# A change to a kernel

A Trainium2 kernel in Tile. Each change is traced through the code before it is run; then its result is given, and at the end why.

## The inputs

From the reference program:

~~~python
kernel_name = 'mk_conv_preact_d2_conv_nchw16_601811'
def setup_inputs(seed: int = 0):
    np.random.seed(seed)
    _w = jnp.asarray
    def _rec_inputs():
        import jax
        import jax.numpy as jnp
        _gk = jax.random.key(seed)
        x = -0.0003929 + 0.9999 * jax.random.normal(jax.random.fold_in(_gk, 1), (16, 16, 256, 256), jnp.float32)
        return x
    x = _rec_inputs()
    def _L0_conv_setup():
        import jax, jax.numpy as jnp
        import numpy as np
        K_SIZE = 3
        PAD = K_SIZE // 2
        def _diag_L(n, k):
            half = k // 2
            d = np.zeros(n, dtype=np.float32)
            d[:half] = 1.0
            d[n - half:] = 1.0
            if 2 * half < k:
                d[half] = 1.0
            return d
        def _circular_pad(w, H, W, k, p):
            w = jnp.roll(jnp.pad(jnp.flip(w, -1), ((0, 0), (0, 0), (0, 0), (0, W - k))), -p, axis=-1)
            w = jnp.roll(jnp.pad(jnp.flip(w, -2), ((0, 0), (0, 0), (0, H - k), (0, 0))), -p, axis=-2)
            return w
        key = jax.random.key(seed)
        kx, kw = jax.random.split(key)
        x = jax.random.normal(kx, (16, 16, 256, 256), dtype=jnp.float32)
        weight = jax.random.normal(kw, (16, 16, 3, 3), dtype=jnp.float32) * (2.0 / (16 * 9)) ** 0.5
        return {'x': x, 'weight': weight}
    _L0_conv_all = _L0_conv_setup()
    _L0_conv_in = {k: v for k, v in _L0_conv_all.items() if k in ('weight', )}
    del _L0_conv_all
    def _L1_conv_setup():
        import jax, jax.numpy as jnp
        import numpy as np
        TWO_PI = 2.0 * np.pi
        def _fftfreq(n, d):
            k = (jnp.arange(n) + n // 2) % n - n // 2
            return k.astype(jnp.float32) / (n * d)
        key = jax.random.key(seed)
        ks = jax.random.split(key, 7)
        B, Cin, Cout, Ny, Nx, M1, M2 = (16, 16, 16, 256, 256, 4, 4)
        scale = 1.0 / (Cin * Cout)
        def crand(k, shape):
            kr, ki = jax.random.split(k)
            return (scale * jax.random.uniform(kr, shape) + 1j * scale * jax.random.uniform(ki, shape)).astype(jnp.complex64)
        x = jax.random.normal(ks[0], (B, Cin, Ny, Nx), dtype=jnp.float32)
        ty = jnp.arange(Ny, dtype=jnp.float32).reshape(1, Ny)
        tx = jnp.arange(Nx, dtype=jnp.float32).reshape(1, Nx)
        weights_pole1 = crand(ks[1], (Cin, Cout, M1))
        weights_pole2 = crand(ks[2], (Cin, Cout, M2))
        weights_residue = crand(ks[3], (Cin, Cout, M1, M2))
        return {'x': x, 'ty': ty, 'tx': tx, 'weights_pole1': weights_pole1, 'weights_pole2': weights_pole2, 'weights_residue': weights_residue}
    _L1_conv_all = _L1_conv_setup()
    _L1_conv_in = {k: v for k, v in _L1_conv_all.items() if k in ('ty', 'tx', 'weights_pole1', 'weights_pole2', 'weights_residue', )}
    del _L1_conv_all
    return {
        "x": x,
        "L0_conv_weight": _L0_conv_in["weight"],
        "L1_conv_ty": _L1_conv_in["ty"],
        "L1_conv_tx": _L1_conv_in["tx"],
        "L1_conv_weights_pole1": _L1_conv_in["weights_pole1"],
        "L1_conv_weights_pole2": _L1_conv_in["weights_pole2"],
        "L1_conv_weights_residue": _L1_conv_in["weights_residue"],
    }
~~~

## The kernel

This version passes the check below. Parts that the changes do not touch are left out, as marked.

~~~python
from contextlib import ExitStack
import numpy as np
import concourse.bass as bass
import concourse.tile as tile
from concourse import mybir
from concourse.masks import make_identity
from concourse._compat import with_exitstack
FP = mybir.dt.float32
AF = mybir.ActivationFunctionType
ALU = mybir.AluOpType
AX = mybir.AxisListType
PSUM = bass.MemoryType.PSUM
DRAM = bass.MemoryType.DRAM
C = 16
N = 256
P = 128
NT = 43
NPAIR = 22
NFY = 129
PAD = 1024
PI = float(np.pi)
@with_exitstack
def conv_then_laplace_kernel(ctx: ExitStack, tc: tile.TileContext, a: dict, out: bass.AP):
    nc = tc.nc
    x = a["x"]
    B = x.shape[0]
    SB = 4 * B
    cp = ctx.enter_context(tc.tile_pool(name="const", bufs=1))
    dp = ctx.enter_context(tc.tile_pool(name="scratch", bufs=1, space=DRAM))
    def const(name, shape, src=None):
        t = cp.tile(shape, FP, name=name, tag=name)
        nc.sync.dma_start(out=t, in_=a[name] if src is None else src)
        return t
    tabs = cp.tile([P, 2, 2, N], FP, name="tabs", tag="tabs")
    nc.sync.dma_start(out=tabs[:, 0], in_=a["tab_cos"].rearrange("(h p) n -> p h n", p=P))
# ... lines 36 to 39 left out
    ident = cp.tile([P, P], FP, name="ident", tag="ident")
    make_identity(nc, ident)
    o2 = cp.tile([P, B, 2, 64], FP, name="o2", tag="o2")
    vD = [dp.tile([N, C, N], FP, name=f"vD{b}", tag=f"vD{b}") for b in range(B)]
    x1D = dp.tile([32, N * B * P + PAD], FP, name="x1D", tag="x1D")
    x1nD = dp.tile([N, B, 32], FP, name="x1nD", tag="x1nD")
    wD = dp.tile([2, P, B, C * N + 64], FP, name="wD", tag="wD")
    cD = dp.tile([P, 2, C, N], FP, name="cD", tag="cD")
    eD = dp.tile([2, P, C, N], FP, name="eD", tag="eD")
    def omega(o, k, d):
        nc.vector.tensor_scalar(o, k, d, 2.0 * PI, ALU.mult, ALU.mult)
    step = cp.tile([P, 2, 2], FP, name="step", tag="step")
    nc.sync.dma_start(out=step[:, 0], in_=a["ty"][:, 0:2].to_broadcast([P, 2]))
    nc.sync.dma_start(out=step[:, 1], in_=a["tx"][:, 0:2].to_broadcast([P, 2]))
    rd = cp.tile([P, 2], FP, name="rd", tag="rd")
    nc.vector.tensor_tensor(rd, step[:, :, 1], step[:, :, 0], ALU.subtract)
    nc.vector.tensor_scalar(rd, rd, float(N), None, ALU.mult)
    nc.vector.reciprocal(rd, rd)
# ... lines 58 to 60 left out
    tp = ptab.enter_context(tc.tile_pool(name="tables", bufs=1))
    vmr = tp.tile([P, 2, B, C], FP, name="vmr", tag="vmr")
    hat = [tp.tile([P, 2, C, P], FP, name=f"hat{j}", tag=f"hat{j}") for j in range(2)]
    coef = [tp.tile([P, C, C, 4, 2], FP, name=f"coef{j}", tag=f"coef{j}") for j in range(2)]
    p1 = ExitStack()
    wp = p1.enter_context(tc.tile_pool(name="conv_w", bufs=1))
    xp = p1.enter_context(tc.tile_pool(name="xt", bufs=2))
    vp = p1.enter_context(tc.tile_pool(name="vt", bufs=2))
    sp = p1.enter_context(tc.tile_pool(name="stats", bufs=2))
    sw = p1.enter_context(tc.tile_pool(name="setup", bufs=1))
    pc = p1.enter_context(tc.tile_pool(name="p_conv", bufs=4, space=PSUM))
    pst = p1.enter_context(tc.tile_pool(name="p_stat", bufs=2, space=PSUM))
    psu = p1.enter_context(tc.tile_pool(name="p_setup", bufs=2, space=PSUM))
    def load1(name, shape):
        t = wp.tile(shape, FP, name=name, tag=name)
        nc.sync.dma_start(out=t, in_=a[name])
        return t
    wband = load1("wband", [P, 3, 96])
    imask = load1("imask", [P, 96])
    g128 = load1("g128", [P, P])
    g96 = load1("g96", [96, 96])
    m16 = load1("m16", [96, C])
    wt1 = load1("wt1", [P, 2, NPAIR, 2])
    wt2 = load1("wt2", [96, 2, NPAIR, 2])
    ones = wp.tile([96, P], FP, name="ones", tag="ones")
    nc.vector.memset(ones, 1.0)
    def sqrt_eps(sd, var, eps, tmp):
        nc.vector.tensor_scalar(var, var, eps, None, ALU.add)
        nc.scalar.activation(sd, var, AF.Sqrt)
        nc.vector.reciprocal(tmp, sd)
        nc.vector.tensor_tensor(tmp, tmp, var, ALU.mult)
        nc.vector.tensor_tensor(sd, sd, tmp, ALU.add)
        nc.vector.tensor_scalar(sd, sd, 0.5, None, ALU.mult)
    def group_sums(st, n, wt, gmat, tag):
        f = st.rearrange("p t (h s) -> p t h s", s=3)
        mean, m2 = f[:, :, :, 1], f[:, :, :, 2]
        tmp = sp.tile([P, NPAIR, 2], FP, name=f"tmp{tag}", tag=f"tmp{tag}")[:n]
        dev = sp.tile([P, NPAIR, 2], FP, name=f"dev{tag}", tag=f"dev{tag}")[:n]
        s = sp.tile([P, 4], FP, name=f"sum{tag}", tag=f"sum{tag}")[:n]
        nc.vector.tensor_tensor(tmp, mean, wt[:, 0], ALU.mult)
        nc.vector.tensor_reduce(s[:, 0:1], tmp, AX.XY, ALU.add)
        ps = pst.tile([P, 32], FP, name="ps_stat", tag="ps_stat")
        nc.tensor.matmul(ps[:n, 0:1], lhsT=gmat, rhs=s[:, 0:1], start=True, stop=True)
        nc.vector.tensor_copy(s[:, 1:2], ps[:n, 0:1])
        nc.vector.tensor_scalar(dev, mean, s[:, 1:2], None, ALU.subtract)
        nc.vector.tensor_tensor(dev, dev, dev, ALU.mult)
        nc.vector.tensor_tensor(dev, dev, wt[:, 0], ALU.mult)
        nc.vector.tensor_tensor(tmp, m2, wt[:, 1], ALU.mult)
        nc.vector.tensor_tensor(tmp, tmp, dev, ALU.add)
        nc.vector.tensor_reduce(s[:, 2:3], tmp, AX.XY, ALU.add)
        return s
    def load_x(b):
        t = xp.tile([P, NT, N + 2], FP, name="xt", tag="xt")
        st = sp.tile([P, NPAIR, 6], FP, name="xst", tag="xst")
        for yi in range(8):
            eng = (nc.sync, nc.gpsimd)[yi % 2]
            t0 = 1 if yi == 0 else 0
            r0 = 6 * t0 - 1 + yi
            rows = slice(16 * yi, 16 * yi + 16)
            eng.dma_start(out=t[rows, t0 : NT - 1, 1 : N + 1], in_=x[b, :, r0 : 6 * 41 + yi : 6, :])
            r = (249 + yi) % N
            eng.dma_start(out=t[rows, NT - 1, 1 : N + 1], in_=x[b, :, r, :])
            if yi == 0:
                eng.dma_start(out=t[rows, 0, 1 : N + 1], in_=x[b, :, N - 1, :])
        for j in range(NPAIR):
            nc.vector.bn_stats(st[:, j, :], t[:, 2 * j : min(2 * j + 2, NT), 1 : N + 1])
        s = group_sums(st, P, wt1, g128, "x")
        ps = pst.tile([P, 32], FP, name="ps_stat", tag="ps_stat")
        nc.tensor.matmul(ps[:, 0:1], lhsT=g128, rhs=s[:, 2:3], start=True, stop=True)
        q = sp.tile([P, 8], FP, name="xq", tag="xq")
        var, sd, tmp, r, nb = (q[:, j : j + 1] for j in range(5))
        nc.vector.tensor_copy(var, ps[:, 0:1])
        sqrt_eps(sd, var, 1e-5, tmp)
        nc.vector.reciprocal(r, sd)
        nc.vector.tensor_scalar(nb, s[:, 1:2], r, -1.0, ALU.mult, ALU.mult)
        wc = sp.tile([P, 96], FP, name="wc", tag="wc")
        nc.vector.scalar_tensor_tensor(wc, imask, sd, wband[:, 1, :], ALU.mult, ALU.add)
        for t0 in range(0, NT, 11):
            ts = slice(t0, min(t0 + 11, NT))
            nc.scalar.activation(
                t[:, ts, 1 : N + 1], t[:, ts, 1 : N + 1], AF.Identity, bias=nb, scale=r
            )
            nc.gpsimd.tensor_copy(t[:, ts, 0:1], t[:, ts, N : N + 1])
            nc.gpsimd.tensor_copy(t[:, ts, N + 1 : N + 2], t[:, ts, 1:2])
        return t, wc, s
    def conv(b, loaded):
        t, wc, s = loaded
        mean = s[0:96, 1:2]
        st = sp.tile([P, NPAIR, 6], FP, name="vst", tag="vst")[:96]
        for t0 in range(0, NT, 8):
            n = min(8, NT - t0)
            vt = vp.tile([96, 8, N], FP, name="vt", tag="vt")
            for j in range(0, n, 2):
                m = min(2, n - j)
                ps = pc.tile([96, 2, N], FP, name="ps_conv", tag="ps_conv")
                for tap in (0, 1, 2):
                    nc.tensor.matmul(
                        ps[:, :m],
                        lhsT=wc if tap == 1 else wband[:, tap, :],
                        rhs=t[:, t0 + j : t0 + j + m, 2 - tap : 2 - tap + N],
                        start=tap == 0,
                        stop=tap == 2,
                    )
                nc.scalar.activation(vt[:, j : j + m], ps[:, :m], AF.Identity, bias=mean)
                nc.vector.bn_stats(st[:, (t0 + j) // 2, :], vt[:, j : j + m])
            if t0 + n < NT:
                n_full = n
            else:
                n_full = n - 1
                last = vD[b][N - 6 : N].rearrange("yo c x -> (yo c) x")
                nc.sync.dma_start(out=last[32:96], in_=vt[32:96, n - 1])
            nc.sync.dma_start(
                out=vD[b][6 * t0 : 6 * (t0 + n_full)].rearrange("(t yo) c x -> (yo c) t x", yo=6),
                in_=vt[:, :n_full],
            )
        return st
    def v_stats(b, st):
        s = group_sums(st, 96, wt2, g96, "v")
        r = sp.tile([96, 2, C], FP, name="vrhs", tag="vrhs")
        nc.vector.tensor_scalar(r[:, 0], m16, s[:, 0:1], None, ALU.mult)
        nc.vector.tensor_scalar(r[:, 1], m16, s[:, 2:3], None, ALU.mult)
        ps = pst.tile([P, 32], FP, name="ps_stat", tag="ps_stat")
        nc.tensor.matmul(ps, lhsT=ones, rhs=r.rearrange("p s c -> p (s c)"), start=True, stop=True)
        q = sp.tile([P, 4, C], FP, name="vq", tag="vq")
        mean, var, sd, tmp = (q[:, j] for j in range(4))
        nc.vector.tensor_copy(q[:, 0:2].rearrange("p s c -> p (s c)"), ps)
        sqrt_eps(sd, var, 1e-5, tmp)
        nc.vector.reciprocal(vmr[:, 0, b], sd)
        nc.vector.tensor_scalar(mean, mean, -1.0, None, ALU.mult)
        nc.vector.tensor_tensor(vmr[:, 1, b], mean, vmr[:, 0, b], ALU.mult)
    def make_hat(side):
        kcol = sw.tile([P, 2], FP, name="s_kcol", tag="s_kcol")
# ... lines 193 to 195 left out
        re = [sw.tile([P, n], FP, name="s_re", tag=f"s_re{h}") for h in range(2)]
        im = [sw.tile([P, n], FP, name="s_im", tag=f"s_im{h}") for h in range(2)]
        for cc in (slice(0, n // 2), slice(n // 2, n)):
            pb = sw.tile([P, n // 2, 2], FP, name="s_pb", tag="s_a")
            nc.sync.dma_start(out=pb, in_=a[f"pole{side + 1}"][cc].partition_broadcast(P))
            for h in range(2):
                w, r = im[h][:, cc], re[h][:, cc]
                den = sw.tile([P, n // 2], FP, name="s_den", tag="s_b")
                nc.vector.tensor_scalar(w, pb[:, :, 1], -1.0, kcol[:, h : h + 1], ALU.mult, ALU.add)
                nc.gpsimd.tensor_tensor(den, w, w, ALU.mult)
                nc.gpsimd.tensor_tensor(r, pb[:, :, 0], pb[:, :, 0], ALU.mult)
                nc.gpsimd.tensor_tensor(den, den, r, ALU.add)
                nc.vector.reciprocal(den, den)
                nc.gpsimd.tensor_tensor(r, pb[:, :, 0], den, ALU.mult)
                nc.vector.scalar_tensor_tensor(w, w, -1.0, den, ALU.mult, ALU.mult)
        neg = [sw.tile([P, n], FP, name="s_neg", tag=("s_a", "s_b")[h]) for h in range(2)]
        for h in range(2):
            nc.gpsimd.tensor_scalar(neg[h], re[h], -1.0, None, ALU.mult)
        hv = hat[side].rearrange("p h i (m r) -> p h (i m) r", r=2)
        for yc in range(2):
            yy = slice(yc * P, yc * P + P)
            for half in range(2):
                cc = slice(half * 512, half * 512 + 512)
                for ri in range(2):
                    ps = psu.tile([P, 512], FP, name="ps_setup", tag="ps_setup")
                    for h in range(2):
                        first, second = ((neg, im), (im, re))[ri]
                        nc.tensor.matmul(
                            ps, lhsT=cosT[:, h, yy], rhs=first[h][:, cc], start=h == 0, stop=False
                        )
                        nc.tensor.matmul(
                            ps, lhsT=sinT[:, h, yy], rhs=second[h][:, cc], start=False, stop=h == 1
                        )
                    nc.scalar.copy(hv[:, yc, cc, ri], ps)
    def make_coef():
        rs = sw.tile([P, C, 4, 2], FP, name="s_rs", tag="s_a")
        nc.sync.dma_start(out=rs, in_=a["res_kq"])
        u = sw.tile([P, 4, C, 4], FP, name="s_u", tag="s_b")
# ... lines 234 to 238 left out
        nc.vector.tensor_scalar(u[:, 3], rr, m1, None, ALU.mult)
        nc.vector.tensor_tensor(u[:, 0], u[:, 0], u[:, 2], ALU.subtract)
        nc.vector.tensor_tensor(u[:, 1], u[:, 1], u[:, 3], ALU.add)
        nc.vector.tensor_scalar(u[:, 2], u[:, 1], -1.0, None, ALU.mult)
        for k in range(C):
# ... lines 244 to 246 left out
    def make_exps(which):
        pl = sw.tile([P, C, 2], FP, name="s_pl", tag="s_pl")
        nc.sync.dma_start(out=pl, in_=a[f"pole_e{which + 1}"])
        t = sw.tile([P, N], FP, name="s_t", tag="s_t")
        nc.sync.dma_start(out=t, in_=a[("ty", "tx")[which]].to_broadcast([P, N]))
        sign, phase, turns = (cols[:, 2 + 3 * which + j : 3 + 3 * which + j] for j in range(3))
        pim = sw.tile([P, C], FP, name="s_pim", tag="s_pim")
        nc.vector.tensor_scalar(pim, pl[:, :, 1], sign, None, ALU.mult)
        for q in range(4):
            th = sw.tile([P, 4, N], FP, name="s_th", tag="s_b")
            rn = sw.tile([P, 4, N], FP, name="s_rn", tag="s_re0")
            ex = sw.tile([P, 4, N], FP, name="s_ex", tag="s_im0")
            for j in range(4):
                i = 4 * q + j
                nc.vector.tensor_scalar(th[:, j], t, pim[:, i : i + 1], None, ALU.mult)
                nc.scalar.activation(ex[:, j], t, AF.Exp, scale=pl[:, i, 0:1])
            nc.vector.tensor_scalar(rn, th, 1.0 / (2 * PI), turns, ALU.mult, ALU.add)
            magic = 1.5 * 2.0**23
            nc.vector.tensor_scalar(rn, rn, magic, None, ALU.add)
            nc.vector.tensor_scalar(rn, rn, magic, None, ALU.subtract)
            c1 = 6.28125
            c2 = float(np.float32(1.93500518798828125e-3))
            c3 = 2 * np.pi - c1 - c2
            for c in (c1, c2, c3):
                nc.vector.scalar_tensor_tensor(th, rn, -float(c), th, ALU.mult, ALU.add)
            nc.vector.tensor_scalar(th, th, phase, 3.1415925, ALU.add, ALU.min)
            nc.vector.tensor_scalar(th, th, -3.1415925, None, ALU.max)
            nc.scalar.activation(th, th, AF.Sin)
            nc.gpsimd.tensor_tensor(th, th, ex, ALU.mult)
            nc.sync.dma_start(out=eD[which][:, 4 * q : 4 * q + 4, :], in_=th)
    def make_c_start():
        pk = sw.tile([P, C, 4, 2], FP, name="s_pk", tag="s_pk")
        rk = sw.tile([P, C, 4, 2], FP, name="s_rk", tag="s_rk")
        nc.sync.dma_start(out=pk, in_=a["pole2_i"])
        nc.sync.dma_start(out=rk, in_=a["res_ip"])
        om = sw.tile([P, N], FP, name="s_om", tag="s_om")
        nc.sync.dma_start(out=om, in_=a["krow"].to_broadcast([P, N]))
        omega(om, om, rd[:, 1:2])
        z = sw.tile([P, 5, C, 4], FP, name="s_z", tag="s_z")
        npi, pr2, sa, sc, tmp = (z[:, j] for j in range(5))
        m0, m1 = cols[:, 0:1], cols[:, 1:2]
        rr, ri = rk[:, :, :, 0], rk[:, :, :, 1]
        nc.vector.tensor_scalar(npi, pk[:, :, :, 1], -1.0, None, ALU.mult)
        nc.vector.tensor_tensor(pr2, pk[:, :, :, 0], pk[:, :, :, 0], ALU.mult)
        nc.vector.tensor_scalar(sa, ri, m0, 0.5, ALU.mult, ALU.mult)
        nc.vector.tensor_scalar(tmp, rr, m1, 0.5, ALU.mult, ALU.mult)
        nc.vector.tensor_tensor(sa, sa, tmp, ALU.subtract)
        nc.vector.tensor_scalar(sc, rr, m0, -0.5, ALU.mult, ALU.mult)
# ... lines 295 to 298 left out
    def make_c(ks, om, npi, pr2, sa, sc):
        for k in ks:
            w = sw.tile([P, 4, N], FP, name="s_w", tag="s_re1")
            den = sw.tile([P, 4, N], FP, name="s_cden", tag="s_im1")
# ... lines 303 to 312 left out
            c = sw.tile([P, 2, N], FP, name="s_c", tag="s_c")
# ... lines 314 to 329 left out
    before = None
# ... lines 331 to 334 left out
        st = conv(b, now)
        if before is not None:
            v_stats(b - 1, before)
        before = st
# ... lines 339 to 342 left out
    p1 = ExitStack()
    kp = p1.enter_context(tc.tile_pool(name="b_const", bufs=1))
    vp = p1.enter_context(tc.tile_pool(name="vy", bufs=3))
    stp = p1.enter_context(tc.tile_pool(name="gather", bufs=3))
    gp = p1.enter_context(tc.tile_pool(name="gs", bufs=3))
    prp = p1.enter_context(tc.tile_pool(name="prod", bufs=1))
    pa = p1.enter_context(tc.tile_pool(name="p_dft", bufs=4, space=PSUM))
    pd = p1.enter_context(tc.tile_pool(name="p_d", bufs=2, space=PSUM))
    po = p1.enter_context(tc.tile_pool(name="p_o2", bufs=2, space=PSUM))
    fy = kp.tile([P, 2, NFY * 2], FP, name="fy", tag="fy")
    nc.sync.dma_start(out=fy, in_=a["fy"].rearrange("(h p) n -> p h n", p=P))
    jmat = kp.tile([P, 3, P], FP, name="jmat", tag="jmat")
    nc.sync.dma_start(out=jmat, in_=a["jmat"])
    for b in range(B):
        gat = [stp.tile([P, NFY, C, 2], FP, name="gat", tag="gat") for _ in range(2)]
        prod = [prp.tile([P, C, P], FP, name=f"prod{j}", tag=f"prod{j}") for j in range(2)]
        for i0 in range(0, C, 4):
            vy = vp.tile([P, 2, 4, N], FP, name="vy", tag="vy")
            for h in range(2):
                nc.sync.dma_start(out=vy[:, h], in_=vD[b][h * P : h * P + P, i0 : i0 + 4, :])
            psd = pd.tile([P, 4, P], FP, name="psd", tag="psd")
            for j in range(4):
# ... lines 365 to 373 left out
                gs = gp.tile([P, 2, P], FP, name="gs", tag="gs")
                for xc in range(2):
                    xx = slice(xc * P, xc * P + P)
                    ps = pa.tile([P, 512], FP, name="ps_dft", tag="ps_dft")
# ... lines 378 to 418 left out
        acc = gp.tile([P, 2, 64], FP, name="acc", tag="acc")
# ... lines 420 to 426 left out
        ps = po.tile([P, 2, 64], FP, name="ps_o2", tag="ps_o2")
# ... lines 428 to 436 left out
    kp = p2.enter_context(tc.tile_pool(name="m_const", bufs=1))
    t1p = p2.enter_context(tc.tile_pool(name="t1", bufs=4))
    t2p = p2.enter_context(tc.tile_pool(name="t2", bufs=2))
    big = p2.enter_context(tc.tile_pool(name="big", bufs=1))
    abp = p2.enter_context(tc.tile_pool(name="ab", bufs=2))
    uvp = p2.enter_context(tc.tile_pool(name="uv", bufs=1))
    trp = p2.enter_context(tc.tile_pool(name="tr", bufs=2))
    wop = p2.enter_context(tc.tile_pool(name="wo", bufs=2))
    px = p2.enter_context(tc.tile_pool(name="p_x", bufs=2, space=PSUM))
    pg = p2.enter_context(tc.tile_pool(name="p_s", bufs=2, space=PSUM))
    pm = p2.enter_context(tc.tile_pool(name="p_mix", bufs=2, space=PSUM))
    pt = p2.enter_context(tc.tile_pool(name="p_tr", bufs=1, space=PSUM))
    pi = p2.enter_context(tc.tile_pool(name="p_inv", bufs=1, space=PSUM))
    ct = kp.tile([P, 2, C, N], FP, name="ct", tag="ct")
    nc.sync.dma_start(out=ct, in_=cD)
    p1i = kp.tile([P, C, 2], FP, name="p1i", tag="p1i")
    nc.sync.dma_start(out=p1i, in_=a["pole1_ip"])
    pimS = kp.tile([P, 2, C], FP, name="pimS", tag="pimS")
    prU = kp.tile([P, 4, C], FP, name="prU", tag="prU")
# ... lines 456 to 462 left out
    abd = big.tile([P, N, SB], FP, name="abd", tag="abd")
    nc.gpsimd.memset(abd, 0.0)
    BQ = min(4, B)
    state = {}
    def forward(g):
        nf = 4 if g < 32 else 1
        m = nf * 32
        for b0 in range(0, B, BQ):
            t1 = t1p.tile([P, 2, BQ, P], FP, name="t1", tag="t1")
            t2 = t2p.tile([P, 2, BQ, P], FP, name="t2", tag="t2")
# ... lines 473 to 484 left out
            for b in range(0, BQ, 2):
                ps = px.tile([P, 2, N], FP, name="ps_x", tag="ps_x")
# ... lines 487 to 506 left out
    def weights(g):
        nf = 4 if g < 32 else 1
        m = nf * 32
        w = uvp.tile([P, 2, 4, C], FP, name="uv_w", tag="uv_w")[:, :, :nf]
        den = uvp.tile([P, 2, 4, C], FP, name="uv_den", tag="uv_den")[:, :, :nf]
        u = uvp.tile([P, 2, 4, C], FP, name="uv_u", tag="uv_u")[:, :, :nf]
        v = uvp.tile([P, 2, 4, C], FP, name="uv_v", tag="uv_v")[:, :, :nf]
        shape = [P, nf, C]
        pr2, pre, pim = (prU[:, j].unsqueeze(1).to_broadcast(shape) for j in range(3))
        for st in range(2):
# ... lines 517 to 529 left out
        uv = uvp.tile([P, C, 2, 2, 4, 2], FP, name="uv", tag="uv")
        for st in range(2):
# ... lines 532 to 539 left out
        sg = big.tile([P, N, 2 * C], FP, name="sg", tag="sg")
        for k in range(C):
            ab = abp.tile([P, 4, 4, C, 2], FP, name="ab", tag="ab")
# ... lines 543 to 557 left out
            ps = pg.tile([P, 2, N], FP, name="ps_s", tag="ps_s")
# ... lines 559 to 573 left out
    def mix(g):
# ... lines 575 to 577 left out
        yt = big.tile([P, P, 2 * C], FP, name="yt", tag="yt")
        if r < 64:
            nc.vector.memset(yt, 0.0)
        for f0 in range(0, P, 16):
            ps = pm.tile([P, 16, 2 * C], FP, name="ps_mix", tag="ps_mix")
# ... lines 583 to 600 left out
    def backward(g):
# ... lines 602 to 604 left out
        for k0 in range(0, C, 4):
            wo = wop.tile([P, 4, N], FP, name="wo", tag="wo")
            for k1 in range(0, 4, 2):
                pst = pt.tile([P, 2, 2, 2, 64], FP, name="ps_tr", tag="ps_tr")
# ... lines 609 to 613 left out
                t1 = trp.tile([P, 2, 2, P], FP, name="tr1", tag="tr1")[:, :, :, : 2 * r]
                t2 = trp.tile([P, 2, 2, P], FP, name="tr2", tag="tr2")[:, :, :, : 2 * r]
# ... lines 616 to 620 left out
                ps = pi.tile([P, 2, N], FP, name="ps_inv", tag="ps_inv")
# ... lines 622 to 633 left out
                if k1:
                    nc.vector.tensor_copy(wo[: 2 * r, k1 : k1 + 2], ps[: 2 * r])
                else:
                    nc.scalar.copy(wo[: 2 * r, k1 : k1 + 2], ps[: 2 * r])
            for ro in range(2):
                s0 = 1 if g == 0 and ro else 0
                if g < 32:
                    dst = wD[ro, 4 * g + s0 : 4 * g + 4]
                elif ro == 0:
                    dst = wD[1, 0:1]
                else:
                    continue
                nc.sync.dma_start(
# ... lines 647 to 659 left out
    kp = p3.enter_context(tc.tile_pool(name="e_const", bufs=1))
    wp = p3.enter_context(tc.tile_pool(name="wl", bufs=3))
    hp = p3.enter_context(tc.tile_pool(name="hl", bufs=3))
    op = p3.enter_context(tc.tile_pool(name="ol", bufs=3))
    ph = p3.enter_context(tc.tile_pool(name="p_h", bufs=3, space=PSUM))
    pf = p3.enter_context(tc.tile_pool(name="p_f", bufs=4, space=PSUM))
    et = kp.tile([P, 2, C, N], FP, name="et", tag="et")
    for j in range(2):
        nc.sync.dma_start(out=et[:, j], in_=eD[j])
    iv = kp.tile([P, 2, N], FP, name="iv", tag="iv")
    nc.sync.dma_start(out=iv, in_=a["iv"])
    for b in range(B):
        for k0 in range(0, C, 4):
            wl = wp.tile([P, 2, 4, N], FP, name="wl", tag="wl")
# ... lines 674 to 678 left out
            vl = wp.tile([P, 2, 4, N], FP, name="vl", tag="vl")
            ol = op.tile([P, 2, 4, N], FP, name="ol", tag="ol")
            for h in range(2):
                nc.gpsimd.dma_start(out=vl[:, h], in_=vD[b][h * P : h * P + P, k0 : k0 + 4, :])
            for j in range(4):
                k = k0 + j
                ps_h = ph.tile([P, N], FP, name="ps_h", tag="ps_h")
                nc.tensor.matmul(
                    ps_h,
                    lhsT=o2[:, b].rearrange("p r m -> p (r m)"),
                    rhs=et[:, 1, k],
                    start=True,
                    stop=True,
                )
                hs = hp.tile([P, N], FP, name="hs", tag="hs")
                nc.scalar.copy(hs, ps_h)
                ps = pf.tile([P, 2, N], FP, name="ps_f", tag="ps_f")
                for h in range(2):
                    zz = slice(h * P, h * P + P)
                    nc.tensor.matmul(ps[:, h], lhsT=iv[:, 0, zz], rhs=wl[:, 0, j], start=True, stop=False)
                    nc.tensor.matmul(ps[:, h], lhsT=iv[:, 1, zz], rhs=wl[:, 1, j], start=False, stop=False)
                    nc.tensor.matmul(ps[:, h], lhsT=et[:, 0, k, zz], rhs=hs, start=False, stop=True)
                nc.vector.tensor_tensor(ol[:, :, j], ps, vl[:, :, j], ALU.add)
            for h in range(2):
                nc.scalar.dma_start(
# ... lines 704 to 707 left out
def _constants():
    c = {}
    f32 = np.float32
    j = np.arange(N)
    th = 2 * np.pi * (np.outer(j, j) % N) / N
    c["tab_cos"], c["tab_sin"] = np.cos(th), np.sin(th)
    for t in (c["tab_cos"], c["tab_sin"]):
        t[np.abs(t) < 1e-12] = 0.0
    c["fy"] = np.stack([c["tab_cos"][:, :NFY], -c["tab_sin"][:, :NFY]], -1).reshape(N, 2 * NFY)
    w = np.where(j[:P] == 0, 1.0, 2.0)[:, None] / N**2
    iv_c, iv_s = w * c["tab_cos"][:P], -w * c["tab_sin"][:P]
    iv_s[0] = c["tab_cos"][P] / N**2
    c["iv"] = np.stack([iv_c, iv_s], 1)
    k = (j + N // 2) % N - N // 2
    c["kcol"] = k.reshape(2, P).T
    c["krow"] = k[None]
    kh = k[:NFY].copy()
    flipped = kh.copy()
    flipped[P] = -flipped[P]
    c["kgrp"] = np.stack([kh, flipped])
    p = np.arange(P)
    c["kmask"] = (p[:, None] // 8 == np.arange(C)[None]).astype(f32)
    cols = np.zeros((P, 16))
    even = p % 2 == 0
    cols[:, 0], cols[:, 1] = even, ~even
    first = p < 64
    cols[:, 2] = np.where(first, 1.0, -1.0)
    cols[:, 3], cols[:, 4] = np.where(first, np.pi / 2, 0), np.where(first, 0.25, 0)
    cols[:, 5] = 1.0
    cols[:, 6], cols[:, 7] = np.where(even, np.pi / 2, 0), np.where(even, 0.25, 0)
    cols[:, 8] = np.where(even, 1.0, -1.0)
    cols[:, 9] = np.where(even, -1.0, 0.0)
    c["cols"] = cols
    yi, ci = p // 16, p % 16
    q = np.arange(96)
    yo, co = q // 16, q % 16
    c["imask"] = (yi[:, None] == yo[None] + 1) & (ci[:, None] == co[None])
    n = 2 * N * N
    c["g128"] = (ci[:, None] // 2 == ci[None] // 2) / n
    c["g96"] = (co[:, None] // 2 == co[None] // 2) / n
    c["m16"] = (co[:, None] // 2 == np.arange(C)[None] // 2) / n
    count = np.where(np.arange(NPAIR) < NPAIR - 1, 256.0, 128.0)
    for name, row in (("wt1", yi - 1), ("wt2", yo)):
        rows = len(row)
        used = np.ones((rows, NPAIR), bool) & ((row >= 0) & (row < 6))[:, None]
        used[:, -1] &= row >= 2
        wt = np.stack([used * count, used * 1.0], 1)
        c[name] = np.repeat(wt[..., None], 2, -1)
    jm = np.zeros((P, 3, P))
    same = p[:, None] // 2 == p[None] // 2
    jm[:, 0] = same & even[None]
    jm[:, 1] = same & ~even[None]
    jm[:, 2] = -jm[:, 1]
    c["jmat"] = jm / N**2
    return {n: np.ascontiguousarray(v, dtype=f32) for n, v in c.items()}
def _laid_out(x, L0_conv_weight, L1_conv_ty, L1_conv_tx, L1_conv_weights_pole1, L1_conv_weights_pole2, L1_conv_weights_residue):
    g = {"x": np.asarray(x), "ty": np.asarray(L1_conv_ty), "tx": np.asarray(L1_conv_tx)}
    w = np.asarray(L0_conv_weight)
    band = np.zeros((8, C, 3, 6, C), w.dtype)
    for yo in range(6):
        for jy in range(3):
            band[yo + 2 - jy, :, :, yo, :] = w[:, :, jy, :].transpose(1, 2, 0)
    g["wband"] = band.reshape(P, 3, 96)
    def pairs(z):
        z = np.ascontiguousarray(z)
        return z.view(np.float32).reshape(z.shape + (2,))
    p1, p2, rs = (
        pairs(np.asarray(z))
        for z in (L1_conv_weights_pole1, L1_conv_weights_pole2, L1_conv_weights_residue)
    )
    g["pole1"], g["pole2"] = p1.reshape(-1, 2), p2.reshape(-1, 2)
    g["res_kq"] = np.repeat(rs.transpose(1, 3, 0, 2, 4).reshape(64, C, 4, 2), 2, 0)
    g["res_ip"] = np.repeat(rs.transpose(0, 2, 1, 3, 4).reshape(64, C, 4, 2), 2, 0)
    g["pole2_i"] = np.repeat(p2, 8, 0)
    g["pole1_ip"] = np.repeat(p1.transpose(0, 2, 1, 3).reshape(64, C, 2), 2, 0)
    e1 = p1.transpose(0, 2, 1, 3).reshape(64, C, 2)
    g["pole_e1"] = np.concatenate([e1, e1], 0)
    g["pole_e2"] = np.repeat(p2.transpose(0, 2, 1, 3).reshape(64, C, 2), 2, 0)
    return {n: np.ascontiguousarray(v) for n, v in g.items()}
def kernel(**inputs):
    import concourse.bacc as bacc
    from concourse.bass_utils import run_bass_kernel_spmd
    nc = bacc.Bacc("TRN2", target_bir_lowering=False, num_devices=1)
    arrays, args = {}, {}
    for name, v in {**_laid_out(**inputs), **_constants()}.items():
        arrays[f"in_{name}"] = v
        args[name] = nc.dram_tensor(f"in_{name}", v.shape, mybir.dt.from_np(v.dtype), kind="ExternalInput").ap()
    out = nc.dram_tensor("out_y", arrays["in_x"].shape, FP, kind="ExternalOutput").ap()
    with tile.TileContext(nc) as tc:
        conv_then_laplace_kernel(tc, args, out)
    r = run_bass_kernel_spmd(nc, [arrays], core_ids=[0])
    return r.results[0]["out_y"]
~~~

## The check

Each version is built for the chip and then run in the instruction-level simulator with its race detector on. The run must end, and the outputs must be finite and agree with the reference within bounds. A version can fail by a data race, a semaphore race, a deadlock, NaN or inf, wrong values, a read of memory that it has not written, or a refusal by the build. The simulator fills memory that was never written with NaN and refuses most reads of bytes that still belong to an earlier tile. Tile gives a tile its slot at its first write; tiles of one tag take their slots in the order in which the code first writes them, while other ready work may be reordered; a deadlock over slots is found when the kernel is built.

## Change 1, to the kernel above

~~~diff
--- before.py
+++ after.py
@@ -14,8 +14,6 @@
 C = 16
 N = 256
 P = 128
-NT = 43
-NPAIR = 22
 NFY = 129
 PAD = 1024
 PI = float(np.pi)
@@ -65,25 +63,27 @@
     p1 = ExitStack()
     wp = p1.enter_context(tc.tile_pool(name="conv_w", bufs=1))
     xp = p1.enter_context(tc.tile_pool(name="xt", bufs=2))
-    vp = p1.enter_context(tc.tile_pool(name="vt", bufs=2))
+    vp = p1.enter_context(tc.tile_pool(name="vt", bufs=3))
     sp = p1.enter_context(tc.tile_pool(name="stats", bufs=2))
     sw = p1.enter_context(tc.tile_pool(name="setup", bufs=1))
-    pc = p1.enter_context(tc.tile_pool(name="p_conv", bufs=4, space=PSUM))
-    pst = p1.enter_context(tc.tile_pool(name="p_stat", bufs=2, space=PSUM))
-    psu = p1.enter_context(tc.tile_pool(name="p_setup", bufs=2, space=PSUM))
+    pc = p1.enter_context(tc.tile_pool(name="p_conv", bufs=6, space=PSUM))
+    pst = p1.enter_context(tc.tile_pool(name="p_stat", bufs=1, space=PSUM))
+    psu = p1.enter_context(tc.tile_pool(name="p_setup", bufs=1, space=PSUM))
     def load1(name, shape):
         t = wp.tile(shape, FP, name=name, tag=name)
         nc.sync.dma_start(out=t, in_=a[name])
         return t
-    wband = load1("wband", [P, 3, 96])
-    imask = load1("imask", [P, 96])
+    wband = load1("wband", [P, 2, 3, 32])
+    imask = load1("imask", [P, 2, 3, 32])
     g128 = load1("g128", [P, P])
-    g96 = load1("g96", [96, 96])
-    m16 = load1("m16", [96, C])
-    wt1 = load1("wt1", [P, 2, NPAIR, 2])
-    wt2 = load1("wt2", [96, 2, NPAIR, 2])
-    ones = wp.tile([96, P], FP, name="ones", tag="ones")
+    m16 = load1("m16", [P, C])
+    ones = wp.tile([P, P], FP, name="ones", tag="ones")
     nc.vector.memset(ones, 1.0)
+    wsum = wp.tile([P, 4, 32], FP, name="wsum", tag="wsum")
+    nc.vector.tensor_reduce(wsum[:, 0], wband.rearrange("p h t m -> p m (h t)"), AX.X, ALU.add)
+    nc.vector.tensor_scalar(wsum[:, 0], wsum[:, 0], 0.25, None, ALU.mult)
+    for c in range(1, 4):
+        nc.vector.tensor_copy(wsum[:, c], wsum[:, 0])
     def sqrt_eps(sd, var, eps, tmp):
         nc.vector.tensor_scalar(var, var, eps, None, ALU.add)
         nc.scalar.activation(sd, var, AF.Sqrt)
@@ -91,94 +91,96 @@
         nc.vector.tensor_tensor(tmp, tmp, var, ALU.mult)
         nc.vector.tensor_tensor(sd, sd, tmp, ALU.add)
         nc.vector.tensor_scalar(sd, sd, 0.5, None, ALU.mult)
-    def group_sums(st, n, wt, gmat, tag):
-        f = st.rearrange("p t (h s) -> p t h s", s=3)
-        mean, m2 = f[:, :, :, 1], f[:, :, :, 2]
-        tmp = sp.tile([P, NPAIR, 2], FP, name=f"tmp{tag}", tag=f"tmp{tag}")[:n]
-        dev = sp.tile([P, NPAIR, 2], FP, name=f"dev{tag}", tag=f"dev{tag}")[:n]
-        s = sp.tile([P, 4], FP, name=f"sum{tag}", tag=f"sum{tag}")[:n]
-        nc.vector.tensor_tensor(tmp, mean, wt[:, 0], ALU.mult)
-        nc.vector.tensor_reduce(s[:, 0:1], tmp, AX.XY, ALU.add)
+    def group_moments(st, tag):
+        s = sp.tile([P, 8], FP, name=f"sum{tag}", tag=f"sum{tag}")
+        nc.vector.bn_aggr(s[:, 0:2], st)
         ps = pst.tile([P, 32], FP, name="ps_stat", tag="ps_stat")
-        nc.tensor.matmul(ps[:n, 0:1], lhsT=gmat, rhs=s[:, 0:1], start=True, stop=True)
-        nc.vector.tensor_copy(s[:, 1:2], ps[:n, 0:1])
-        nc.vector.tensor_scalar(dev, mean, s[:, 1:2], None, ALU.subtract)
-        nc.vector.tensor_tensor(dev, dev, dev, ALU.mult)
-        nc.vector.tensor_tensor(dev, dev, wt[:, 0], ALU.mult)
-        nc.vector.tensor_tensor(tmp, m2, wt[:, 1], ALU.mult)
-        nc.vector.tensor_tensor(tmp, tmp, dev, ALU.add)
-        nc.vector.tensor_reduce(s[:, 2:3], tmp, AX.XY, ALU.add)
+        nc.tensor.matmul(ps[:, 0:1], lhsT=g128, rhs=s[:, 0:1], start=True, stop=True)
+        nc.vector.tensor_copy(s[:, 2:3], ps[:, 0:1])
+        nc.vector.tensor_tensor(s[:, 3:4], s[:, 0:1], s[:, 2:3], ALU.subtract)
+        nc.vector.scalar_tensor_tensor(
+            s[:, 4:5], s[:, 3:4], s[:, 3:4], s[:, 1:2], ALU.mult, ALU.add
+        )
         return s
     def load_x(b):
-        t = xp.tile([P, NT, N + 2], FP, name="xt", tag="xt")
-        st = sp.tile([P, NPAIR, 6], FP, name="xst", tag="xst")
-        for yi in range(8):
-            eng = (nc.sync, nc.gpsimd)[yi % 2]
-            t0 = 1 if yi == 0 else 0
-            r0 = 6 * t0 - 1 + yi
-            rows = slice(16 * yi, 16 * yi + 16)
-            eng.dma_start(out=t[rows, t0 : NT - 1, 1 : N + 1], in_=x[b, :, r0 : 6 * 41 + yi : 6, :])
-            r = (249 + yi) % N
-            eng.dma_start(out=t[rows, NT - 1, 1 : N + 1], in_=x[b, :, r, :])
-            if yi == 0:
-                eng.dma_start(out=t[rows, 0, 1 : N + 1], in_=x[b, :, N - 1, :])
-        for j in range(NPAIR):
-            nc.vector.bn_stats(st[:, j, :], t[:, 2 * j : min(2 * j + 2, NT), 1 : N + 1])
-        s = group_sums(st, P, wt1, g128, "x")
+        t = xp.tile([P, 33, N + 2], FP, name="xt", tag="xt")
+        nc.sync.dma_start(out=t[:, 0:17], in_=x[b][:, 0:17])
+        nc.sync.dma_start(out=t[:, 17:33], in_=x[b][:, 17:33])
+        st = sp.tile([P, C, 6], FP, name="xst", tag="xst")
+        for j in range(C):
+            nc.vector.bn_stats(st[:, j, :], t[:, 2 * j : 2 * j + 2, 1 : N + 1])
+        s = group_moments(st, "x")
         ps = pst.tile([P, 32], FP, name="ps_stat", tag="ps_stat")
-        nc.tensor.matmul(ps[:, 0:1], lhsT=g128, rhs=s[:, 2:3], start=True, stop=True)
+        nc.tensor.matmul(ps[:, 0:1], lhsT=g128, rhs=s[:, 4:5], start=True, stop=True)
         q = sp.tile([P, 8], FP, name="xq", tag="xq")
-        var, sd, tmp, r, nb = (q[:, j : j + 1] for j in range(5))
+        var, sd, tmp, r, nb, bias = (q[:, j : j + 1] for j in range(6))
         nc.vector.tensor_copy(var, ps[:, 0:1])
         sqrt_eps(sd, var, 1e-5, tmp)
         nc.vector.reciprocal(r, sd)
-        nc.vector.tensor_scalar(nb, s[:, 1:2], r, -1.0, ALU.mult, ALU.mult)
-        wc = sp.tile([P, 96], FP, name="wc", tag="wc")
-        nc.vector.scalar_tensor_tensor(wc, imask, sd, wband[:, 1, :], ALU.mult, ALU.add)
-        for t0 in range(0, NT, 11):
-            ts = slice(t0, min(t0 + 11, NT))
-            nc.scalar.activation(
-                t[:, ts, 1 : N + 1], t[:, ts, 1 : N + 1], AF.Identity, bias=nb, scale=r
-            )
-            nc.gpsimd.tensor_copy(t[:, ts, 0:1], t[:, ts, N : N + 1])
-            nc.gpsimd.tensor_copy(t[:, ts, N + 1 : N + 2], t[:, ts, 1:2])
-        return t, wc, s
+        nc.vector.tensor_scalar(nb, s[:, 2:3], r, -1.0, ALU.mult, ALU.mult)
+        wc = sp.tile([P, 2, 3, 32], FP, name="wc", tag="wc")
+        nc.vector.scalar_tensor_tensor(
+            wc.rearrange("p h t m -> p (h t m)"),
+            wband.rearrange("p h t m -> p (h t m)"),
+            r,
+            imask.rearrange("p h t m -> p (h t m)"),
+            ALU.mult,
+            ALU.add,
+        )
+        ps = pst.tile([P, 32], FP, name="ps_stat", tag="ps_stat")
+        nc.tensor.matmul(
+            ps[:, 0:1], lhsT=wsum.rearrange("p c m -> p (c m)"), rhs=nb, start=True, stop=True
+        )
+        nc.vector.tensor_copy(bias, ps[:, 0:1])
+        return t, wc, bias
     def conv(b, loaded):
-        t, wc, s = loaded
-        mean = s[0:96, 1:2]
-        st = sp.tile([P, NPAIR, 6], FP, name="vst", tag="vst")[:96]
-        for t0 in range(0, NT, 8):
-            n = min(8, NT - t0)
-            vt = vp.tile([96, 8, N], FP, name="vt", tag="vt")
-            for j in range(0, n, 2):
-                m = min(2, n - j)
-                ps = pc.tile([96, 2, N], FP, name="ps_conv", tag="ps_conv")
-                for tap in (0, 1, 2):
+        t, wc, bias = loaded
+        st = sp.tile([P, 32, 6], FP, name="vst", tag="vst")
+        vts, acc = {}, {}
+        for step in range(4 * 6 + 3):
+            for c in range(4):
+                for r in range(4):
+                    at = step if r < 2 else step - 3
+                    if not 0 <= at < 24:
+                        continue
+                    u, n = at // 6, at % 6
+                    phase, tap = n // 3, n % 3
+                    if n == 0 and c == 0:
+                        acc[r] = pc.tile([P, 2, N], FP, name="ps_conv", tag="ps_conv")
+                    q = 8 * u + c + phase
+                    rows = slice(32 * r, 32 * r + 32)
                     nc.tensor.matmul(
-                        ps[:, :m],
-                        lhsT=wc if tap == 1 else wband[:, tap, :],
-                        rhs=t[:, t0 + j : t0 + j + m, 2 - tap : 2 - tap + N],
-                        start=tap == 0,
-                        stop=tap == 2,
+                        acc[r][32 * c : 32 * c + 32],
+                        lhsT=wc[rows, phase, tap],
+                        rhs=t[rows, q : q + 5 : 4, 2 - tap : 2 - tap + N],
+                        start=n == 0,
+                        stop=n == 5,
                     )
-                nc.scalar.activation(vt[:, j : j + m], ps[:, :m], AF.Identity, bias=mean)
-                nc.vector.bn_stats(st[:, (t0 + j) // 2, :], vt[:, j : j + m])
-            if t0 + n < NT:
-                n_full = n
-            else:
-                n_full = n - 1
-                last = vD[b][N - 6 : N].rearrange("yo c x -> (yo c) x")
-                nc.sync.dma_start(out=last[32:96], in_=vt[32:96, n - 1])
-            nc.sync.dma_start(
-                out=vD[b][6 * t0 : 6 * (t0 + n_full)].rearrange("(t yo) c x -> (yo c) t x", yo=6),
-                in_=vt[:, :n_full],
-            )
+            for r in range(4):
+                at = step if r < 2 else step - 3
+                if not 0 <= at < 24 or at % 6 != 5:
+                    continue
+                u = at // 6
+                if r == 0:
+                    vts[u] = vp.tile([P, 4, 2, N], FP, name="vt", tag="vt")
+                vt = vts[u]
+                nc.scalar.activation(vt[:, r], acc[r], AF.Identity, bias=bias)
+                nc.vector.bn_stats(st[:, 4 * u + r, :], vt[:, r])
+                if r % 2:
+                    y = 64 * (r - 1) + 16 * u
+                    for h in range(2):
+                        for tt in range(2):
+                            y0 = y + 64 * h + 8 * tt
+                            nc.gpsimd.dma_start(
+                                out=vD[b][y0 : y0 + 8].rearrange("y c x -> (y c) x"),
+                                in_=vt[:, r - 1 + h, tt],
+                            )
         return st
     def v_stats(b, st):
-        s = group_sums(st, 96, wt2, g96, "v")
-        r = sp.tile([96, 2, C], FP, name="vrhs", tag="vrhs")
+        s = group_moments(st, "v")
+        r = sp.tile([P, 2, C], FP, name="vrhs", tag="vrhs")
         nc.vector.tensor_scalar(r[:, 0], m16, s[:, 0:1], None, ALU.mult)
-        nc.vector.tensor_scalar(r[:, 1], m16, s[:, 2:3], None, ALU.mult)
+        nc.vector.tensor_scalar(r[:, 1], m16, s[:, 4:5], None, ALU.mult)
         ps = pst.tile([P, 32], FP, name="ps_stat", tag="ps_stat")
         nc.tensor.matmul(ps, lhsT=ones, rhs=r.rearrange("p s c -> p (s c)"), start=True, stop=True)
         q = sp.tile([P, 4, C], FP, name="vq", tag="vq")
@@ -738,21 +740,14 @@
     cols[:, 8] = np.where(even, 1.0, -1.0)
     cols[:, 9] = np.where(even, -1.0, 0.0)
     c["cols"] = cols
-    yi, ci = p // 16, p % 16
-    q = np.arange(96)
-    yo, co = q // 16, q % 16
-    c["imask"] = (yi[:, None] == yo[None] + 1) & (ci[:, None] == co[None])
-    n = 2 * N * N
-    c["g128"] = (ci[:, None] // 2 == ci[None] // 2) / n
-    c["g96"] = (co[:, None] // 2 == co[None] // 2) / n
-    c["m16"] = (co[:, None] // 2 == np.arange(C)[None] // 2) / n
-    count = np.where(np.arange(NPAIR) < NPAIR - 1, 256.0, 128.0)
-    for name, row in (("wt1", yi - 1), ("wt2", yo)):
-        rows = len(row)
-        used = np.ones((rows, NPAIR), bool) & ((row >= 0) & (row < 6))[:, None]
-        used[:, -1] &= row >= 2
-        wt = np.stack([used * count, used * 1.0], 1)
-        c[name] = np.repeat(wt[..., None], 2, -1)
+    ci = p % 16
+    im = np.zeros((4, 2, C, 2, 3, 2, C))
+    for yo in range(2):
+        im[:, 1 - yo, np.arange(C), yo, 1, yo, np.arange(C)] = 1.0
+    c["imask"] = im.reshape(P, 2, 3, 32)
+    same_group = ci[:, None] // 2 == ci[None] // 2
+    c["g128"] = same_group / 16.0
+    c["m16"] = (ci[:, None] // 2 == np.arange(C)[None] // 2) / 16.0
     jm = np.zeros((P, 3, P))
     same = p[:, None] // 2 == p[None] // 2
     jm[:, 0] = same & even[None]
@@ -761,13 +756,20 @@
     c["jmat"] = jm / N**2
     return {n: np.ascontiguousarray(v, dtype=f32) for n, v in c.items()}
 def _laid_out(x, L0_conv_weight, L1_conv_ty, L1_conv_tx, L1_conv_weights_pole1, L1_conv_weights_pole2, L1_conv_weights_residue):
-    g = {"x": np.asarray(x), "ty": np.asarray(L1_conv_ty), "tx": np.asarray(L1_conv_tx)}
+    g = {"ty": np.asarray(L1_conv_ty), "tx": np.asarray(L1_conv_tx)}
+    x = np.asarray(x)
+    xp = np.concatenate([x[..., -1:], x, x[..., :1]], -1)
+    rows = 64 * np.arange(4)[:, None, None] + 2 * np.arange(33) - 1 + np.arange(2)[:, None]
+    g["x"] = xp[:, :, rows % N].transpose(0, 2, 3, 1, 4, 5).reshape(-1, P, 33, N + 2)
     w = np.asarray(L0_conv_weight)
-    band = np.zeros((8, C, 3, 6, C), w.dtype)
-    for yo in range(6):
-        for jy in range(3):
-            band[yo + 2 - jy, :, :, yo, :] = w[:, :, jy, :].transpose(1, 2, 0)
-    g["wband"] = band.reshape(P, 3, 96)
+    band = np.zeros((4, 2, C, 2, 3, 2, C), w.dtype)
+    for j in range(2):
+        for phase in range(2):
+            for yo in range(2):
+                dy = j - 1 - yo + 2 * phase
+                if abs(dy) <= 1:
+                    band[:, j, :, phase, :, yo, :] = w[:, :, 1 - dy, :].transpose(1, 2, 0)
+    g["wband"] = band.reshape(P, 2, 3, 32)
     def pairs(z):
         z = np.ascontiguousarray(z)
         return z.view(np.float32).reshape(z.shape + (2,))
@@ -792,7 +794,7 @@
     for name, v in {**_laid_out(**inputs), **_constants()}.items():
         arrays[f"in_{name}"] = v
         args[name] = nc.dram_tensor(f"in_{name}", v.shape, mybir.dt.from_np(v.dtype), kind="ExternalInput").ap()
-    out = nc.dram_tensor("out_y", arrays["in_x"].shape, FP, kind="ExternalOutput").ap()
+    out = nc.dram_tensor("out_y", (arrays["in_x"].shape[0], C, N, N), FP, kind="ExternalOutput").ap()
     with tile.TileContext(nc) as tc:
         conv_then_laplace_kernel(tc, args, out)
     r = run_bass_kernel_spmd(nc, [arrays], core_ids=[0])
~~~

### Trace

1. Hunks in order.
 - `NT`, `NPAIR` go.
 - `vt` pool goes from 2 to 3 bufs. PSUM pools become `p_conv` 6, `p_stat` 1, `p_setup` 1.
 - `wband`, `imask` become [P,2,3,32], `m16` [P,16], `ones` [P,P]. `g96`, `wt1`, `wt2` go. `wsum` [P,4,32] is new.
 - `group_sums` becomes `group_moments`, built on `bn_aggr`.
 - `load_x` reads a host-laid-out `x` of [B,P,33,258]; the weights are scaled instead of the data, and a `bias` column is new.
 - `conv` uses 32x32 array tiles, four accumulators `acc[r]`, and `st` of [P,32,6].
 - `v_stats` uses columns 0 and 4 of `s`.
 - Host constants, `_laid_out` and the output shape follow.

2. Space. A `ps_conv` tile is 2·256·4 = 2048 bytes, one bank; 6+1+1 = 8 banks, which is all of PSUM. SBUF: `xt` falls from 2·43·258·4 = 88752 to 2·33·258·4 = 68112 bytes, while `vt` gains one 8192-byte slot. The tiles `wsum`, the wider `wband`, `imask` and `wc`, and `vst` add less than the 12 KiB that remain. No question of room arises.

3. Host layout of `x`. `rows` has shape (4,2,33) with value 64r + j + 2q − 1, and the transpose gives partition (r, j, ci). For r=0, j=0, q=0 the row is −1 mod 256 = 255, the circular halo. For r=3, j=1, q=32 it is 192+64−1+1 = 256 mod 256 = 0. Columns 0 and 257 hold x[255] and x[0], which is what the removed `nc.gpsimd.tensor_copy` lines made. Shapes agree with `t[:, 0:17]` and `t[:, 17:33]`, and all 33 columns of rows are written.

4. Are the weights right? The old relation was `band[yo + 2 - jy]`, input offset dy = yi−1−yo = 1−jy. The new line uses `w[:, :, 1 - dy, :]` with dy = j−1−yo+2·phase. For yo=0 the offsets −1, 0, 1 come from (j,phase) = (0,0), (1,0), (0,1); for yo=1 from (1,0), (0,1), (1,1). Each appears once. `imask` marks j=1−yo, phase=yo, tap 1, which is dy=0. It closes.

5. Algebra. Old: conv((x−mean)/sd) + sd·(x−mean)/sd + mean. New: `wc` = wband·r + imask applied to raw x, plus the sum of weights times nb, where nb = −mean·r. These are equal. `wsum` reduces over phase and tap; the matmul over 128 partitions adds both j and the four copies of r, and the 0.25 removes the fourfold count. Its output partition is 32c + m, as for `acc`. The padding is true circular data, so the constant bias holds at the edges too.

6. Statistics for x. `for j in range(C)` runs j = 0..15, and `st` is [P, C, 6] = [P,16,6]. First write `st[:, 0, :]`, last `st[:, 15, :]`: every record is filled before `bn_aggr(s[:, 0:2], st)`. Data slots 0..31 cover rows 64r−1..64r+62 once each, so all partitions have equal counts, and 1/16 matches 4·2·2 partitions per group. `s[:, 4:5]` is dev²+var, and `var` is its group mean. Right.

7. Matmul tiles. At step 0, r=0 and 1, c=0..3 issue with n=0: lhsT at partitions 32r, output at partitions 32c, so K=32, M=32. Row tiles r write different `acc[r]` tiles, hence different banks while both are live; the Trainium skill's PSUM page says that different row tiles cannot access the same bank at the same time. Do the four `start` matmuls in one bank clear each other? That page makes the zero region the bank times the written quadrants, and each c owns one quadrant. No clash. Index range: q = 8u+c+phase, at most 24+3+1 = 28; `q : q + 5 : 4` gives 28 and 32, inside 33.

8. Slots. `acc[0]`, `acc[1]` open at steps 0, 6, 12, 18; `acc[2]`, `acc[3]` at 3, 9, 15, 21. At step 6 the first two were already copied out at step 5. Four are live against six slots, no cycle. `vt` for u=0 opens at step 5 and ends at step 8; u=1 opens at 11. Three slots suffice. `ps_stat` with one slot is always read by a `tensor_copy` before the next tile is written.

9. Stores. `vt[:, r]` partition is (c, yo, co) and tt adds 4 to q, that is 8 rows. Row y = 64r+16u+8tt+2c+yo; `y0` = 64(r−1)+16u+64h+8tt over 8 rows, source `vt[:, r - 1 + h, tt]`. Over r=1,3 and u=0..3 all 256 rows are written once.

10. Statistics for v. The allocation is `st = sp.tile([P, 32, 6], ..., tag="vst")`, and the only write is `nc.vector.bn_stats(st[:, 4 * u + r, :], vt[:, r])`. Which records does it reach? `at` is below 24, so u = at//6 is 0..3. First: step 5, u=0, r=0, record 0. Middle: step 14, u=1, r=2, record 6. Last: step 26, at=23, u=3, r=3, record 15. That makes 16 records of 512 elements, which is exactly 128·256·16 / (128·512) = 64 rows per r times four over 16 rows each. So 0..15 are written and 16..31 never are.

11. Does the reader stop at 16? `conv` returns all of `st`; `v_stats` calls `group_moments(st, "v")`, whose `nc.vector.bn_aggr(s[:, 0:2], st)` takes the whole [P,32,6]. No memset of `vst` is printed, and both slots of the tag are written only at records 0..15. Half of the input, 384 bytes a partition, was never written under this name. Those bytes supply counts, means and squared sums, so the result cannot escape them: `s[:, 0:2]` feeds `vmr` through the `ones` matmul. This is certain, on every schedule, at the first `v_stats`.

12. Order of faults. Nothing earlier in the build or the first load stops the run by the steps above. The read itself comes before any spread of NaN from the filled memory, and wrong values would come later still. The failure should therefore surface as an unwritten-memory read in `bn_aggr` on `vst`; NaN is the other name it could be given, since that is what the simulator puts there.

Verdict before the run: it reads memory that it has not written, or goes out of bounds (chance of passing: 3 in 100).

### Result

The version read memory that it had not written, or went out of bounds.

~~~text
RuntimeError: Attempt to read data for sbuf tensor vst_240 (id: 35) accessed memory that's partially uninitialized
~~~

## Trying a fix

Step 10 found this fault: the message's `vst_240` is the [P, 32, 6] tile whose records 16 to 31 are never written, and step 11's whole-tile `bn_aggr` reads them. The allocation must match the 16 records; `xst` already does, so no second place needs it.

~~~diff
--- before.py
+++ after.py
@@ -136,5 +136,5 @@
     def conv(b, loaded):
         t, wc, bias = loaded
-        st = sp.tile([P, 32, 6], FP, name="vst", tag="vst")
+        st = sp.tile([P, 16, 6], FP, name="vst", tag="vst")
         vts, acc = {}, {}
         for step in range(4 * 6 + 3):
~~~

With 16 records, indices `4 * u + r` from 0 to 15 fill the tile exactly, and `bn_aggr` reads only written bytes with equal counts. The tile shrinks, so room is not at risk. What remains is what the early stop hid: the convolution's values, the stores and the later phases, which have not been run to the end with this layout. The trace's sums for them hold, so that risk is small. Chance of passing: 93 in 100.

The patched version passed the check.

The run confirms that sizing `vst` to its 16 records cures the fault: allocation, writes and the `bn_aggr` read now agree. It also ends with outputs within the bounds, so nothing that the early stop hid fails the check; it was run in the simulator, not on a chip. The patch adds no order and gives up no part of the change, and no other printed place needs mending.

## Why change 1 failed

The rule is the check's own: no read of memory that was never written. Before the change, `NPAIR` was 22 and `(t0 + j) // 2` ran 0..21, so every record had a writer. A chip would likely be harmed too (not run): by the code, `bn_aggr` would fold leftover SBUF bytes into the mean and variance that feed `vmr`.

The trace in hindsight. The trace's forecast was right, decided by steps 10 and 11, which hold but for one quotient in step 10.

Two side statements are false. Step 2 says "the wider `wband`": it shrinks from 3·96·4 = 1152 to 2·3·32·4 = 768 bytes a partition. Step 10 says 16 records is "exactly 128·256·16 / (128·512)": that quotient is 8; the right one is 16·256·256 / (128·512) = 16. Neither touches the finding.

The message settles that nothing unprinted filled the tail of `vst`. The patched version differs in that one allocation and passes, so the run showed no fault in the weights, halo, PSUM tiling or slots that steps 3 to 9 had examined.

To carry over. When a change reshapes a statistics tile and hands the whole of it to an aggregating read such as `bn_aggr`, run the writer's index to its last trip and compare the count of records written with the allocated dimension.
